# A change to a kernel

A Trainium2 kernel in raw Bass. Each change is traced through the code before it is run; then its result is given, and at the end why.

## The inputs

From the reference program:

~~~python
kernel_name = 'mk_perceiver_d1_seqx_r2_258c3a'
~~~

The reference program's inputs, by name, type and shape:

~~~text
x: float32 [16, 64, 512]
ctx_1024: float32 [16, 1601, 512]
mask_BxSxS2_ik1: int32 [16, 64, 1601]
L0_xattn_gamma: float32 [512]
L0_xattn_beta: float32 [512]
L0_attn_W_qkv: float32 [1536, 512]
L0_attn_W_out: float32 [512, 512]
L0_ffn_router_w: float32 [8, 512]
L0_ffn_expert_w1: float32 [8, 2048, 512]
L0_ffn_expert_w2: float32 [8, 512, 2048]
~~~

## The kernel

This version passes the check below. Parts that the changes do not touch are left out, as marked.

~~~python
from contextlib import ExitStack
import concourse.bass as bass
from concourse import mybir
ALU = mybir.AluOpType
ACT = mybir.ActivationFunctionType
AX = mybir.AxisListType
F32 = mybir.dt.float32
F32R = mybir.dt.float32r
I32 = mybir.dt.int32
P = 128
BATCH, SEQ, D = 16, 64, 512
T = 1601
TILES = BATCH * SEQ // P
KC = D // P
BLK = 512
CHUNKS = -(-T // P)
T_REST = T - (CHUNKS - 1) * P
NBLK = -(-T // BLK)
EXPERTS, FFN = 8, 2048
FB = FFN // BLK
FC = FFN // P
WB, WBLK = 2 * FB, KC * BLK
# ... lines 23 to 25 left out
ROOM = TOKENS // P + 1
PLACES = EXPERTS * ROOM
ROW = 16
WIDTHS = (288, 320, 288, 272, 256, 248, 240, 240)
MORE = 15
WIDEST = max(WIDTHS)
KINDS = WIDTHS + (P,)
LAG = 2
RING = 4
UP_BANKS = 3
TURN = 7
# ... lines 37 to 43 left out
C_ID, C_TRI, C_ONE, C_ME, C_SPARE, C_EXP = 0, P, 2 * P, 3 * P, 3 * P + 1, 3 * P + 2
# ... lines 45 to 50 left out
RESTS = 3
LAST = TILES - 1
def fill_order():
# ... lines 54 to 56 left out
    for kind in ("xq", "rest0", "rest1", "qr"):
# ... lines 58 to 61 left out
    for kind in ("xq", "rest0", "rest1"):
        yield kind, 1, 0
    for r in range(1, TILES):
        for n in range(NBLK):
            yield "p", r - 1, n
        for kind, t in (("logit", r - 3), ("xn", r - 2), ("qr", r), ("rank", r - 3), ("g", r - 2), ("s", r - 2),
                        ("u", r - 2), ("pt", r - 2), ("out", r - 2), ("xq", r + 1), ("rest0", r + 1),
                        ("rest1", r + 1), ("xr", r - 2)):
            if 0 <= t < TILES:
# ... lines 71 to 80 stand in the diff
def by_act(kind, t, n):
    if kind == "xn":
# ... lines 83 to 85 left out
def filled_at(kind, t, n=0):
    return FILL[kind, t, n] + 1
def copied_at(kind, t, n=0):
    i = FILL[kind, t, n]
    return ACTS[i], ACTS[:i + 1].count(ACTS[i])
def bank_at(kind, t, n=0):
    return NBLK + FILL[kind, t, n] % BANKS
def bank_before(kind, t, n=0):
    i = FILL[kind, t, n]
    return copied_at(*FILLS[i - BANKS]) if i >= BANKS else None
def scored_at(j, blk):
    return j * (NBLK - 1) + blk + 1
def summed_at(j, blk):
    return j * NBLK + PV_ORDER.index(blk) + 1
class Steps:
    def __init__(self, engine, semaphore):
        self.engine, self.semaphore, self.before, self.n = engine, semaphore, 0, 0
# ... lines 103 to 106 left out
    def enter(self, turn, per_turn):
        self.start = self.before + self.n
        self.before, self.n, self.per_turn = turn * per_turn + self.start, 0, per_turn
    def leave(self, turns):
        assert self.n == self.per_turn, self.n
        self.before, self.n = self.start + turns * self.per_turn, 0
def tiles_in(width):
# ... lines 114 to 119 stand in the diff
PER_TURNED_TILE = [len(tiles_in(width)) * int(width > 2 * P) for width in KINDS]
class Window:
    def __init__(self, kind, turn=None):
        self.kind, self.turn, self.width = kind, turn, KINDS[kind]
        self.tiles = tiles_in(self.width)
        self.turned = self.width > 2 * P
        self.par, self.ring = kind % 2, kind % 3
    def at(self, per_window, k=0):
        base = sum(per_window[:self.kind]) + k
        return base if self.turn is None else self.turn * per_window[self.kind] + base
STATIC = [Window(kind) for kind in range(EXPERTS)]
def block_due(w, c):
    if c % 2:
        return None
    if c < 8:
        return w, 4 + c // 2
# ... lines 136 to 141 stand in the diff
    same = [v for v in STATIC[:w.kind] if not v.turned and (w.turned or v.par == w.par)]
    return same[-1].at(PER_TILE, len(same[-1].tiles)) if same else 0
def build(nc, x, ctx_in, ctx_turned, mask, gamma, beta, w_qkv, w_out, w_router, w1, w2, consts, acc):
    tokens_x = nc.dram_tensor("tokens_x", (TOKENS + P, D), F32, kind="Internal").ap()
    slots_m = nc.dram_tensor("slots_m", (PLACES * P, ROW), F32, kind="Internal").ap()
    with ExitStack() as stack:
        def sb(name, shape, dt=F32):
            return stack.enter_context(nc.sbuf_tensor(name, shape, dt))
        def sem(name):
            return stack.enter_context(nc.semaphore(name))
        res = sb("res", [P, TILES * D])
        cst = sb("cst", [P, C_END])
        small = sb("small", [P, 64])
        route = sb("route", [P, 1400])
        zeros = sb("zeros", [P, D])
# ... lines 157 to 164 stand in the diff
        yT = sb("yT", [P, KC, WIDEST])
# ... lines 166 to 174 stand in the diff
        hid = sb("hid", [P, 2, WIDEST])
        sb("arena_end", [P, 392])
        def view(at, *dims):
            n = 1
            for d in dims:
                n *= d
            a = arena[:, at:at + n]
            if len(dims) == 2:
                a = a.rearrange("p (a b) -> p a b", a=dims[0])
            if len(dims) == 3:
                a = a.rearrange("p (a b c) -> p a b c", a=dims[0], b=dims[1])
            return a
        ident = cst[:, C_ID:C_ID + P]
# ... lines 188 to 197 left out
        xn = arena[:, 4096:4608]
        xnT = view(4608, KC, P)
        gT = view(5120, KC, P)
        uu = arena[:, 5632:6144]
        xr = [arena[:, 6144 + i * D:6144 + (i + 1) * D] for i in range(2)]
        xrT = view(7168, KC, P)
# ... lines 204 to 206 left out
        mask_sb = arena[:, 8192:8192 + T].bitcast(I32)
        bound = arena[:, 9793:9793 + T]
        prob = arena[:, 11394:11394 + T]
# ... lines 210 to 215 stand in the diff
        probT = view(37888, CHUNKS, P)
        xqT = view(39552, KC, P)
        xq = arena[:, 40064:40064 + D]
# ... lines 219 to 222 left out
        rest = [view(42632 + i * 2 * D, 2, D) for i in range(RESTS)]
        yb = [yb_space[:, i * D:(i + 1) * D] for i in range(2)]
        xg = [rows_space[:, t, :] for t in range(3)]
        xT_parts = [[xT[:, par, part, :].rearrange("p (k t) -> p k t", k=KC) for part in range(2)] for par in range(2)]
# ... lines 227 to 231 left out
        var, half = small[:, 9:10], small[:, 18:19]
# ... lines 233 to 236 left out
        at = [0]
        def rt(*dims):
            n = dims[0] * (dims[1] if len(dims) == 2 else 1)
            a = route[:, at[0]:at[0] + n]
            at[0] += n
            return a.rearrange("p (a b) -> p a b", a=dims[0]) if len(dims) == 2 else a
        logit, logit2, tmp, rank = rt(EXPERTS), rt(EXPERTS), rt(EXPERTS), rt(EXPERTS)
# ... lines 244 to 247 left out
        cum = [rt(EXPERTS) for _ in range(TILES + 1)]
        best, low, posf, token = rt(TOP_K), rt(1), rt(TOP_K), rt(1)
        ratio = [rt(1) for _ in range(2)]
# ... lines 251 to 257 stand in the diff
        order_f, count_p, over, lots, base = (rt(EXPERTS) for _ in range(5))
        step_order, step_base, ends = rt(EXPERTS), rt(EXPERTS), rt(EXPERTS + 1)
        over_i, lots_i = rt(EXPERTS).bitcast(I32), rt(EXPERTS).bitcast(I32)
# ... lines 261 to 264 left out
        more_e, more_at = rt(MORE).bitcast(I32), rt(MORE).bitcast(I32)
        assert at[0] <= 1400
        ps = stack.enter_context(nc.psum_tensor("ps", [P, 8 * BLK], F32))
        def bank(i, n=1):
            return ps[:, i * BLK:(i + n) * BLK]
# ... lines 270 to 275 stand in the diff
        v_own, p_own = sem("v_own"), sem("p_own")
        xq_ready = sem("xq_ready")
        filled = sem("filled")
        copied = {True: sem("copied_by_act"), False: sem("copied_by_dve")}
        scored = sem("scored")
# ... lines 281 to 284 left out
        pv_block = sem("pv_block")
# ... lines 286 to 300 left out
        order_ready, more_ready = sem("order_ready"), sem("more_ready")
        row_steps = sem("row_steps")
        m_here = sem("m_here")
        x_here = [sem(f"x_here{t}") for t in range(3)]
        raw_here = [sem(f"raw_here{j}") for j in range(WB)]
        w_high_ready, w_ready = sem("w_high_ready"), sem("w_ready")
        x_turned, x_high_ready, x_ready = sem("x_turned"), sem("x_high_ready"), sem("x_ready")
        up_done, gelu_done = sem("up_done"), sem("gelu_done")
        h_high_ready, h_ready = sem("h_high_ready"), sem("h_ready")
# ... lines 310 to 316 stand in the diff
        def load_block(eng, e, j):
            w, n = (w2, j // 2) if j % 2 else (w1, j // 2)
            eng.dma_start(w_raw[j], w[bass.ds(e, 1), :, n * WBLK:(n + 1) * WBLK].rearrange("o p n -> p (o n)")
                          ).then_inc(raw_here[j], 16)
        def wait_past(eng, semaphore, value):
            if not isinstance(value, int) or value > 0:
                eng.wait_ge(semaphore, value)
        def tile_of(j):
            return res[:, j * D:(j + 1) * D]
        def runs(j):
            return 0 <= j < TILES
        def carry_waits(dve):
            dve.memset(small[:, 20:21], 0.0)
        def carry_pool_waits(pool, own, column=22):
# ... lines 331 to 335 left out
        def wait_copied(eng, kind, t, n=0):
            act, count = copied_at(kind, t, n)
            eng.wait_ge(copied[act], count)
# ... lines 339 to 350 stand in the diff
                for b in range(2):
                    sp.dma_start(rest[p % RESTS][0:T_REST, b, :], ctx_in[2 * p + b, (CHUNKS - 1) * P:T, :]
                                 ).then_inc(rest_here[p % RESTS], 16)
            def load_turned(p, blk):
                if p >= 1:
                    sp.wait_ge(scored, scored_at(p - 1, blk))
# ... lines 357 to 363 left out
            def store_sum(t):
                act, count = copied_at("out", t)
                sp.wait_ge(copied[act], count)
                sp.dma_start(acc[t * P:(t + 1) * P, :], tile_of(t)).then_inc(acc_set, 16)
            def store_token(t):
                sp.wait_ge(xn2_ready, t + 1)
                sp.dma_start(tokens_x[t * P:(t + 1) * P, :], xr[t % 2]).then_inc(x_out[t % 2], 16)
            sp.dma_start(res[:, 0:D], x[0:P, :]).then_inc(x_in, 16)
            sp.dma_start(raw_q, w_qkv[:, 0:WBLK].rearrange("p (k h) -> p k h", k=KC)).then_inc(wq_in, 16)
            sp.dma_start(raw_k, w_qkv[:, WBLK:2 * WBLK].rearrange("p (k h) -> p k h", k=KC)).then_inc(wk_in, 16)
# ... lines 374 to 380 left out
            sp.dma_start(raw_v, w_qkv[:, 2 * WBLK:].rearrange("p (k h) -> p k h", k=KC)).then_inc(wv_in, 16)
# ... lines 382 to 385 left out
            sp.dma_start(slots_m.rearrange("(p s) d -> p s d", p=P), nobody).then_inc(zero_out, 16)
            sp.dma_start(tokens_x[TOKENS:TOKENS + P, :], zeros[:]).then_inc(zero_out, 16)
            sp.dma_start(acc[TOKENS:TOKENS + P, :], zeros[:]).then_inc(acc_set, 16)
# ... lines 389 to 397 left out
            for r in range(1, TILES):
                if runs(r + 1):
# ... lines 400 to 419 stand in the diff
                store_token(t)
            sp.wait_ge(acc_set, 16 * (TILES + 1))
            for par in range(2):
                sp.wait_ge(x_out[par], 16 * (TILES // 2))
            sp.wait_ge(order_ready, 1)
            for w in STATIC[1:]:
                e = sp.value_load(order_i[0:1, w.kind:w.kind + 1], min_val=0, max_val=EXPERTS - 1)
                before = STATIC[w.kind - 1]
                for f in range(FB):
                    sp.wait_ge(up_done, before.at(PER_CHUNK, 4 * f + 4))
                    load_block(sp, e, 2 * f)
                    sp.wait_ge(down_done, before.at(PER_CHUNK, 4 * f + 4))
# ... lines 432 to 445 stand in the diff
            def bounds(p):
                pool.wait_ge(mask_in, p * 16 + 16)
# ... lines 448 to 450 left out
                pool.tensor_scalar(bound, mask_sb, 0, MASKED - LIMIT, ALU.is_equal, ALU.mult).then_inc(bound_ready, 1)
            def add_bias(j):
                pool.wait_ge(xq_ready, j + 1)
                carry_pool_waits(pool, own)
                pool.tensor_tensor(tile_of(j), tile_of(j), bet, ALU.add).then_inc(biased, 1)
# ... lines 456 to 460 left out
            def send(t):
                par = t % 2
# ... lines 463 to 470 left out
            pool.iota(row_no, pattern=[[1, PLACES]], base=0, channel_multiplier=PLACES).then_inc(row_counted, 1)
# ... lines 472 to 485 left out
            for t in range(LAST - 2, TILES):
                send(t)
# ... lines 488 to 511 stand in the diff
            pool.wait_ge(order_ready, 1)
            for w in STATIC[1:]:
                fetch(w, pool.value_load(row_i[0:1, w.kind:w.kind + 1], min_val=0, max_val=(EXPERTS - 1) * ROOM * P))
                if w.kind == 2:
# ... lines 516 to 534 stand in the diff
            def open_fill(kind, t, n=0):
                if (prev := bank_before(kind, t, n)) is not None:
# ... lines 537 to 539 left out
            def turn_weights(kind, raw, hc):
                o = open_fill(kind, 0, hc)
                for k in range(KC):
                    mm = pe.transpose(o[:, k * P:(k + 1) * P], raw[:, k, hc * P:(hc + 1) * P], ident)
                mm.then_inc(filled, 1)
            def fold(kind, left, right):
                for m in range(KC):
                    o = open_fill(kind, 0, m)
                    for hc in range(KC):
                        mm = pe.matmul(o, left[:, hc, m * P:(m + 1) * P], right[:, hc, :],
                                       start=(hc == 0), stop=(hc == KC - 1))
                    mm.then_inc(filled, 1)
            def turn_rows(kind, t, rows):
                o = open_fill(kind, t)
                for k in range(KC):
                    mm = pe.transpose(o[:, k * P:(k + 1) * P], rows[:, k * P:(k + 1) * P], ident)
                mm.then_inc(filled, 1)
# ... lines 557 to 559 left out
            def turn_rest(p):
                pe.wait_ge(rest_here[p % RESTS], p // RESTS * 32 + 32)
                for b in range(2):
# ... lines 563 to 566 left out
                    mm.then_inc(filled, 1)
            def scores(p, blk):
# ... lines 569 to 573 left out
                for k in range(KC):
                    for b in range(2):
                        mm = pe.matmul(bank(blk)[64 * b:64 * b + 64, :], xqT[:, k, 64 * b:64 * b + 64],
                                       ctxT[blk][:, b, k, :], start=(k == 0), stop=(k == KC - 1))
                mm.then_inc(scored, 1)
            def rest_scores(p):
                wait_copied(pe, "rest1", p)
                o = open_fill("qr", p)
                for k in range(KC):
                    for b in range(2):
                        mm = pe.matmul(o[64 * b:64 * b + 64, 0:T_REST], xqT[:, k, 64 * b:64 * b + 64],
                                       ctxT_rest[:, b, k, :], start=(k == 0), stop=(k == KC - 1))
                mm.then_inc(filled, 1)
            def turn_prob(j):
                pe.wait_ge(exp_done, j + 1)
                for n, blk in enumerate(PV_ORDER):
                    o = open_fill("p", j, n)
                    for c in range(4 * blk, min(4 * blk + 4, CHUNKS)):
                        m = P if c < CHUNKS - 1 else T_REST
                        rows = prob_by_row[:, blk, c % 4, :] if blk < NBLK - 1 else prob[:, c * P:T]
                        mm = pe.transpose(o[0:m, (c % 4) * P:(c % 4 + 1) * P], rows, ident)
                    mm.then_inc(filled, 1)
            def sums(j, blk):
                n = PV_ORDER.index(blk)
# ... lines 598 to 604 stand in the diff
                chunks = range(4 * blk, min(4 * blk + 4, CHUNKS))
# ... lines 606 to 612 stand in the diff
                mm.then_inc(pv_block, 1)
            def turn_first(t):
                pe.wait_ge(xn_ready, t + 1)
                turn_rows("xn", t, xn)
            def keys(t):
                wait_copied(pe, "xn", t)
                o = open_fill("g", t)
                for hc in range(KC):
                    for k in range(KC):
                        mm = pe.matmul(o[:, hc * P:(hc + 1) * P], scores_w[:, k, hc * P:(hc + 1) * P], xnT[:, k, :],
                                       start=(k == 0), stop=(k == KC - 1))
                mm.then_inc(filled, 1)
            def own_scores(t):
                wait_copied(pe, "g", t)
                o = open_fill("s", t)
                for k in range(KC):
                    mm = pe.matmul(o[:, 0:P], gT[:, k, :], xnT[:, k, :], start=(k == 0), stop=(k == KC - 1))
                mm.then_inc(filled, 1)
            def values(t):
                wait_copied(pe, "xn", t)
                o = open_fill("u", t)
                for k in range(KC):
                    mm = pe.matmul(o, xnT[:, k, :], values_w[:, k, :], start=(k == 0), stop=(k == KC - 1))
                mm.then_inc(filled, 1)
            def turn_own_probs(t):
                wait_copied(pe, "s", t)
                o = open_fill("pt", t)
                pe.transpose(o[:, 0:P], pr, ident).then_inc(filled, 1)
            def weigh(t):
                wait_copied(pe, "pt", t)
                wait_copied(pe, "u", t)
                o = open_fill("out", t)
                pe.matmul(o, prT, uu, start=True, stop=True).then_inc(filled, 1)
            def turn_second(t):
                pe.wait_ge(xn2_ready, t + 1)
                turn_rows("xr", t, xr[t % 2])
            def router(t):
                wait_copied(pe, "xr", t)
                if t == 0:
                    pe.wait_ge(rw_in, 16)
                o = open_fill("logit", t)
                for k in range(KC):
                    mm = pe.matmul(o[:, 0:EXPERTS], xrT[:, k, :], rw_sb[:, k, :], start=(k == 0), stop=(k == KC - 1))
                mm.then_inc(filled, 1)
            def ranks(t):
                par = t % 2
                pe.wait_ge(picked, t + 1)
                o = open_fill("rank", t)[:, 0:EXPERTS]
                pe.matmul(o, before_me, both[par], start=True, stop=False)
                pe.matmul(o, ones, cum[t], start=False, stop=True).then_inc(filled, 1)
# ... lines 663 to 722 left out
            turn_first(LAST - 1)
            sums(LAST, PV_ORDER[2])
# ... lines 725 to 745 stand in the diff
            pe.matmul(bank(6)[:, 0:EXPERTS], ones, cum[TILES], start=True, stop=True).then_inc(count_done, 1)
# ... lines 747 to 755 stand in the diff
                if t == 0:
                    pe.wait_ge(yT_by_act, w.at(PER_TURNED, 2))
                    pe.wait_ge(yT_by_dve, w.at(PER_TURNED, 2))
                else:
                    pe.wait_ge(y_ready, w.at(PER_TILE, t))
                for d in range(KC):
                    mm = pe.transpose(bank(TURN)[0:m, d * P:(d + 1) * P], yT[:, d, a:a + m], ident)
                mm.then_inc(y_turned, 1)
            def up(w, c):
# ... lines 765 to 767 left out
                if c == 0:
                    pe.wait_ge(x_ready, w.at(PER_TILE, len(w.tiles)))
                if c >= UP_BANKS:
                    pe.wait_ge(gelu_done, w.at(PER_CHUNK, c - UP_BANKS + 1))
                else:
                    wait_past(pe, gelu_done, w.at(PER_CHUNK, 0))
# ... lines 774 to 780 left out
                mm.then_inc(up_done, 1)
            def down(w, c):
                f, q = divmod(c, 4)
                pe.wait_ge(h_ready, w.at(PER_CHUNK, c + 1))
# ... lines 785 to 800 left out
                else:
                    cols = slice(q * BLK, (q + 1) * BLK)
                    for t, (a, m) in enumerate(w.tiles):
# ... lines 804 to 806 left out
                        mm = pe.matmul(o, h_low[:, a:a + m], high[:, cols], start=False, stop=final)
                mm.then_inc(down_done, 1)
            for t in range(len(STATIC[0].tiles)):
                turn_x(STATIC[0], t)
            for w in STATIC:
                last = STATIC[w.kind - 1] if w.kind else None
                then = STATIC[w.kind + 1] if w.kind + 1 < EXPERTS else None
                for c in range(FC):
# ... lines 815 to 819 left out
                    if c in (3, 5, 7) and last and last.turned and (c - 3) // 2 < len(last.tiles):
                        turn_y(last, (c - 3) // 2)
                    if c in (9, 11, 13) and then and (c - 9) // 2 < len(then.tiles):
# ... lines 823 to 842 stand in the diff
                act.wait_ge(filled, filled_at(kind, t, n))
                o = bank(bank_at(kind, t, n))
                act.copy(dst, shown(o) if shown else o).then_inc(copied[True], 1)
            def by_chunk(o):
                return o.rearrange("p (k t) -> p k t", k=KC)
            def copy_query(p):
                act.wait_ge(filled, filled_at("xq", p))
                act.mul(xqT, by_chunk(bank(bank_at("xq", p))), SCALE).then_inc(copied[True], 1)
# ... lines 851 to 863 left out
            def own_exps(t):
                act.wait_ge(top_ready, t + 1)
                if t == 0:
                    act.wait_ge(pr_clear, 1)
                else:
                    act.wait_ge(filled, filled_at("pt", t - 1))
                o = bank(bank_at("s", t))
                for b in range(2):
                    q = slice(64 * b, 64 * b + 64)
                    e = nc.scalar.activation(pr[q, 64 * b:64 * b + 64], o[q, 64 * b:64 * b + 64], ACT.Exp,
                                             bias=own_negtop[q, :], scale=SCALE, accum_out=own_sum[q, :])
                e.then_inc(copied[True], 1)
            def gate_exp(t):
                act.wait_ge(picked, t + 1)
                nc.scalar.activation(ratio[t % 2], ratio[t % 2], ACT.Exp).then_inc(ratio_ready, 1)
            def split_high(w, j):
                act.wait_ge(raw_here[j], w.at([1] * len(KINDS), 1) * 16)
                act.copy(w_high[j], w_raw[j]).then_inc(w_high_ready, 1)
# ... lines 882 to 899 left out
            for r in range(1, TILES):
# ... lines 901 to 913 left out
                if runs(r - 2):
                    copy_fill("xr", r - 2, xrT, shown=by_chunk)
            copy_probs(LAST)
            copy_fill("xn", LAST - 1, xnT, shown=by_chunk)
# ... lines 918 to 935 stand in the diff
                wait_past(act, h_ready, w.at(PER_CHUNK, c - 1))
                nc.scalar.activation(hid[:, c % 2, 0:w.width], bank(c % UP_BANKS)[:, 0:w.width], ACT.Gelu).then_inc(gelu_done, 1)
            def high_h(w, c):
                act.wait_ge(gelu_done, w.at(PER_CHUNK, c + 1))
                wait_past(act, down_done, w.at(PER_CHUNK, c - RING + 1))
                act.copy(h_ring[:, c % RING, 0, 0:w.width], hid[:, c % 2, 0:w.width]).then_inc(h_high_ready, 1)
# ... lines 942 to 948 stand in the diff
                wait_past(act, y_turned, w.at(PER_TURNED_TILE))
                for d in range(2):
                    act.copy(yT[:, d, 0:w.width], bank(UP_BANKS + d)[:, 0:w.width]).then_inc(yT_by_act, 1)
# ... lines 952 to 954 left out
            for w in STATIC:
                last = STATIC[w.kind - 1] if w.kind else None
                then = STATIC[w.kind + 1] if w.kind + 1 < EXPERTS else None
                for c in range(FC):
# ... lines 959 to 962 left out
                    if (due := block_due(w.kind, c)):
# ... lines 964 to 980 stand in the diff
            def rsqrt_start(v, variance):
                own.then_next(dve.tensor_scalar(v, variance, EPS, None, ALU.add))
# ... lines 983 to 1000 left out
            def copy_fill(kind, n, dst):
                dve.wait_ge(filled, filled_at(kind, 0, n))
                dve.tensor_copy(dst, bank(bank_at(kind, 0, n))).then_inc(copied[False], 1)
# ... lines 1004 to 1046 left out
            def tops(t):
                dve.wait_ge(filled, filled_at("s", t))
                o = bank(bank_at("s", t))
                for b in range(2):
                    q = slice(64 * b, 64 * b + 64)
                    own.then_next(dve.tensor_reduce(own_top[q, :], o[q, 64 * b:64 * b + 64], AX.X, ALU.max))
                dve.tensor_scalar(own_negtop, own_top, -SCALE, None, ALU.mult).then_inc(top_ready, 1)
            def copy_pt(t):
                wait_copied(dve, "s", t)
                own.then_next(dve.reciprocal(own_inv, own_sum))
                dve.wait_ge(filled, filled_at("pt", t))
                dve.tensor_copy(prT, bank(bank_at("pt", t))[:, 0:P]).then_inc(copied[False], 1)
            def second_norm(t):
                dve.wait_ge(filled, filled_at("out", t))
                dve.scalar_tensor_tensor(out=tile_of(t), in0=bank(bank_at("out", t)), scalar=own_inv,
                                         in1=tile_of(t), op0=ALU.mult, op1=ALU.add).then_inc(copied[False], 1)
                wait_copied(dve, "out", t)
                if t >= 2:
                    dve.wait_ge(filled, filled_at("xr", t - 2))
                    dve.wait_ge(x_out[t % 2], t // 2 * 16)
                normalize(xr[t % 2], tile_of(t)).then_inc(xn2_ready, 1)
# ... lines 1068 to 1070 left out
                dve.tensor_copy(logit, bank(bank_at("logit", t))[:, 0:EXPERTS]).then_inc(copied[False], 1)
# ... lines 1072 to 1090 left out
                dve.tensor_tensor(rank, bank(bank_at("rank", t))[:, 0:EXPERTS], room_row, ALU.add).then_inc(copied[False], 1)
# ... lines 1092 to 1103 left out
            def split_low(w, j):
                dve.wait_ge(w_high_ready, w.at(PER_BLOCK, j + 1))
                dve.tensor_tensor(w_low[j], w_raw[j], w_high[j].bitcast(F32), ALU.subtract).then_inc(w_ready, 1)
# ... lines 1107 to 1127 left out
            for r in range(1, TILES):
# ... lines 1129 to 1135 left out
                if runs(r - 2):
                    tops(r - 2)
                    copy_pt(r - 2)
                    second_norm(r - 2)
# ... lines 1140 to 1159 stand in the diff
            own.then_next(dve.scalar_tensor_tensor(out=key, in0=count, scalar=float(EXPERTS), in1=expert_key,
                                                   op0=ALU.mult, op1=ALU.subtract))
# ... lines 1162 to 1172 left out
            dve.tensor_scalar(row_i, order_f, float(ROOM * P), None, ALU.mult).then_inc(order_ready, 1)
            def count_more():
# ... lines 1175 to 1202 left out
                dve.tensor_scalar(more_at, more_f, base[:, 0:1], float((PLACES - 1) * P), ALU.add, ALU.min
                                  ).then_inc(more_ready, 1)
            def low_h(w, c):
                dve.wait_ge(h_high_ready, w.at(PER_CHUNK, c + 1))
                dve.tensor_tensor(h_ring[:, c % RING, 1, 0:w.width], hid[:, c % 2, 0:w.width],
                                  h_ring[:, c % RING, 0, 0:w.width].bitcast(F32), ALU.subtract).then_inc(h_ready, 1)
# ... lines 1209 to 1215 stand in the diff
                wait_past(dve, y_turned, w.at(PER_TURNED_TILE))
                for d in range(2, KC):
                    dve.tensor_copy(yT[:, d, 0:w.width], bank(UP_BANKS + d)[:, 0:w.width]).then_inc(yT_by_dve, 1)
            def gate(w, t):
                a, m = w.tiles[t]
                if w.turned:
                    dve.wait_ge(y_turned, w.at(PER_TURNED_TILE, t + 1))
                    y = bank(TURN)[0:m, :]
# ... lines 1224 to 1236 stand in the diff
            for w in STATIC:
                last = STATIC[w.kind - 1] if w.kind else None
                then = STATIC[w.kind + 1] if w.kind + 1 < EXPERTS else None
                for c in range(FC):
# ... lines 1241 to 1249 left out
                    if c in (3, 5, 7) and last and last.turned and (c - 3) // 2 < len(last.tiles):
                        gate(last, (c - 3) // 2)
                    if c in (9, 11, 13) and then and (c - 9) // 2 < len(then.tiles):
# ... lines 1253 to 1271 stand in the diff
    import concourse.bacc as bacc
    from concourse.bass_utils import run_bass_kernel_spmd
# ... lines 1274 to 1305 left out
~~~

## The check

Each version is built for the chip and then run in the instruction-level simulator with its race detector on. The run must end, and the outputs must be finite and agree with the reference within bounds. A version can fail by a data race, a semaphore race, a deadlock, NaN or inf, wrong values, a read of memory that it has not written, or a refusal by the build. The simulator fills memory that was never written with NaN and refuses most reads of bytes that still belong to an earlier tile.

## Change 1, to the kernel above

~~~diff
--- before.py
+++ after.py
@@ -71,10 +71,10 @@
                 yield kind, t, 0
     for n in range(NBLK):
         yield "p", LAST, n
-    for kind, t in (("logit", LAST - 2), ("xn", LAST - 1), ("rank", LAST - 2), ("g", LAST - 1), ("u", LAST - 1),
-                    ("s", LAST - 1), ("xn", LAST), ("g", LAST), ("pt", LAST - 1), ("s", LAST), ("out", LAST - 1),
-                    ("u", LAST), ("pt", LAST), ("xr", LAST - 1), ("out", LAST), ("logit", LAST - 1), ("xr", LAST),
-                    ("logit", LAST), ("rank", LAST - 1), ("rank", LAST)):
+    for kind, t in (("logit", LAST - 2), ("xn", LAST - 1), ("rank", LAST - 2), ("g", LAST - 1), ("s", LAST - 1),
+                    ("u", LAST - 1), ("pt", LAST - 1), ("xn", LAST), ("out", LAST - 1), ("g", LAST), ("s", LAST),
+                    ("u", LAST), ("xr", LAST - 1), ("pt", LAST), ("logit", LAST - 1), ("out", LAST),
+                    ("rank", LAST - 1), ("xr", LAST), ("logit", LAST), ("rank", LAST)):
         yield kind, t, 0
 FILLS = list(fill_order())
 FILL = {key: i for i, key in enumerate(FILLS)}
@@ -114,6 +114,7 @@
     return [(a, min(P, width - a)) for a in range(0, width, P)]
 PER_CHUNK = [FC] * len(KINDS)
 PER_BLOCK = [WB] * len(KINDS)
+PER_WINDOW = [1] * len(KINDS)
 PER_TILE = [len(tiles_in(width)) for width in KINDS]
 PER_THIRD = [[int(len(tiles_in(width)) > t) for width in KINDS] for t in range(3)]
 PER_TURNED = [2 * int(width > 2 * P) for width in KINDS]
@@ -136,6 +137,13 @@
     return (w + 1, c // 2 - 4) if w + 1 < EXPERTS else None
 def yb_of(w, t):
     return (w.at(PER_TILE, t)) % 2 if w.turn is None else 0
+def adds_before(w, half):
+    if w.turn is None:
+        return (w.at(PER_TILE) + 1 - half) // 2
+    return STATIC_ADDS[half] + (w.turn if half == 0 else 0)
+STATIC_ADDS = [(sum(PER_TILE[:EXPERTS]) + 1 - half) // 2 for half in range(2)]
+def turn_bank(w, t):
+    return TURN if w.kind or t == 0 else UP_BANKS + t - 1
 def y_bank(w, t):
     return UP_BANKS + 2 * w.par + t
 def y_free(w):
@@ -157,8 +165,8 @@
         row_no = sb("row_no", [P, PLACES], I32)[:]
         with nc.sbuf_tensor("arena", [P, 45704], F32) as arena:
             pass
-        with (nc.sbuf_tensor("before_b", [P, 13312], F32), nc.sbuf_tensor("w_raw_b", [P, 2, WBLK], F32) as w_raw_b,
-              nc.sbuf_tensor("before_a", [P, 8192], F32), nc.sbuf_tensor("w_raw_a", [P, 6, WBLK], F32) as w_raw_a):
+        with (nc.sbuf_tensor("before_raw", [P, 13312], F32), nc.sbuf_tensor("w_raw_a", [P, 6, WBLK], F32) as w_raw_a,
+              nc.sbuf_tensor("w_raw_b", [P, 2, WBLK], F32) as w_raw_b):
             pass
         high_c = sb("high_c", [P, 2, WBLK], F32R)
         h_ring = sb("h_ring", [P, RING, 2, WIDEST], F32R)
@@ -166,9 +174,9 @@
         sb("gap", [P, 256])
         high_a = sb("high_a", [P, 2, WBLK], F32R)
         yb_space = sb("yb_space", [P, 2 * D])
+        low_a = sb("low_a", [P, 6, WBLK], F32R)
         low_b = sb("low_b", [P, 2, WBLK], F32R)
         high_b = sb("high_b", [P, 4, WBLK], F32R)
-        low_a = sb("low_a", [P, 6, WBLK], F32R)
         rows_space = sb("rows_space", [P, 3, D])
         sb("rows_end", [P, 128])
         xT = sb("xT", [P, 2, 2, KC * WIDEST], F32R)
@@ -210,6 +218,7 @@
         prob_by_row = prob[:, 0:T - T_REST].rearrange("q (b p c) -> q b c p", p=P, c=BLK // P)
         ctxb = [view(13312 + i * 4096, 2, 4, D) for i in range(NBLK - 1)]
         ctxT = [view(25600 + i * 4096, 2, KC, BLK) for i in range(NBLK - 1)]
+        ctxb_last = [view(25600 + i * 4096, 2, 4, D) for i in range(NBLK - 1)]
         raw_q, raw_k = [view(17408 + i * WBLK, KC, D) for i in range(2)]
         turned_q, turned_k = [view(21504 + i * WBLK, KC, D) for i in range(2)]
         raw_v, raw_out, turned_v = raw_q, raw_k, turned_q
@@ -251,7 +260,7 @@
         pos = [rt(TOP_K).bitcast(I32) for _ in range(2)]
         meta = [rt(TOP_K, ROW) for _ in range(2)]
         meta_i = [m.bitcast(I32) for m in meta]
-        ahead = [[rt(ROW) for _ in range(3)] for _ in range(3)]
+        ahead = [rt(3, ROW) for _ in range(3)]
         room_row, capacity = rt(EXPERTS), rt(EXPERTS)
         count, key, place = rt(EXPERTS), rt(EXPERTS), rt(EXPERTS)
         pairs, pairs2 = rt(EXPERTS, EXPERTS), rt(EXPERTS, EXPERTS)
@@ -270,6 +279,7 @@
         x_in, x1_in, x_rest_in, cst_in, gb_in = sem("x_in"), sem("x1_in"), sem("x_rest_in"), sem("cst_in"), sem("gb_in")
         wq_in, wk_in, wv_in, wo_in, rw_in = sem("wq_in"), sem("wk_in"), sem("wv_in"), sem("wo_in"), sem("rw_in")
         ctx_here = [sem(f"ctx_here{b}") for b in range(NBLK - 1)]
+        ctx_last_here = [sem(f"ctx_last_here{b}") for b in range(NBLK - 1)]
         ctxT_here = [sem(f"ctxT_here{b}") for b in range(NBLK - 1)]
         rest_here = [sem(f"rest_here{i}") for i in range(RESTS)]
         mask_in = sem("mask_in")
@@ -310,7 +320,7 @@
         down_done = sem("down_done")
         yT_by_act, yT_by_dve = sem("yT_by_act"), sem("yT_by_dve")
         y_turned, y_ready = sem("y_turned"), sem("y_ready")
-        added = sem("added")
+        added = [sem(f"added{half}") for half in range(2)]
         block = stack.enter_context(nc.Block())
         def in_use(eng):
             return eng.value_load(used[0:1, :], min_val=0, max_val=MORE)
@@ -339,12 +349,14 @@
         @block.sync
         def _(sp):
             def load_ctx(p, blk):
-                if p >= 1:
+                if p == LAST:
+                    sp.wait_ge(scored, scored_at(LAST, blk))
+                elif p >= 1:
                     sp.wait_ge(pv_block, summed_at(p - 1, blk))
                 for b in range(2):
-                    sp.dma_start(ctxb[blk][:, b, :, :],
+                    sp.dma_start((ctxb_last if p == LAST else ctxb)[blk][:, b, :, :],
                                  ctx_in[2 * p + b, blk * BLK:(blk + 1) * BLK, :].rearrange("(p c) d -> p c d", p=P)
-                                 ).then_inc(ctx_here[blk], 16)
+                                 ).then_inc((ctx_last_here if p == LAST else ctx_here)[blk], 16)
             def load_rest(p):
                 if p >= RESTS:
                     sp.wait_ge(pv_block, summed_at(p - RESTS, NBLK - 1))
@@ -400,20 +412,22 @@
                     for blk in range(NBLK - 1):
                         load_turned(r + 1, blk)
                 for blk in range(NBLK - 1):
-                    if r == LAST:
-                        sp.wait_ge(scored, scored_at(LAST, blk))
-                        load_block(sp, 0, 2 * blk)
-                        load_block(sp, 0, 2 * blk + 1)
-                    if blk == NBLK - 2 and runs(r - 2):
+                    if r < LAST and blk == NBLK - 2 and runs(r - 2):
                         store_sum(r - 2)
                     load_ctx(r, blk)
                     if blk == 0 and runs(r + 2):
                         load_mask(r + 2)
                         load_rest(r + 2)
+                if r == LAST:
+                    for blk in range(NBLK - 1):
+                        sp.wait_ge(pv_block, summed_at(LAST - 1, blk))
+                        load_block(sp, 0, 2 * blk)
+                        load_block(sp, 0, 2 * blk + 1)
+                    store_sum(r - 2)
                 if runs(r - 2):
                     store_token(r - 2)
+            sp.wait_ge(pv_block, summed_at(LAST, 0))
             for j in range(6, WB):
-                sp.wait_ge(pv_block, summed_at(LAST, 0))
                 load_block(sp, 0, j)
             for t in (LAST - 1, LAST):
                 store_sum(t)
@@ -432,14 +446,15 @@
                     load_block(sp, e, 2 * f + 1)
             sp.wait_ge(more_ready, 1)
             more = in_use(sp)
-            with sp.Fori(0, MORE) as i:
-                with sp.If(more > i):
-                    w = Window(EXPERTS, i)
-                    e = sp.value_load(more_e[0:1, bass.ds(i, 1)], min_val=0, max_val=EXPERTS - 1)
-                    sp.wait_ge(up_done, w.at(PER_CHUNK))
-                    sp.wait_ge(down_done, w.at(PER_CHUNK))
-                    for j in range(WB):
-                        load_block(sp, e, j)
+            with sp.If(more > 0):
+                with sp.Fori(0, MORE) as i:
+                    with sp.If(more > i):
+                        w = Window(EXPERTS, i)
+                        e = sp.value_load(more_e[0:1, bass.ds(i, 1)], min_val=0, max_val=EXPERTS - 1)
+                        sp.wait_ge(up_done, w.at(PER_CHUNK))
+                        sp.wait_ge(down_done, w.at(PER_CHUNK))
+                        for j in range(WB):
+                            load_block(sp, e, j)
         @block.gpsimd
         def _(pool):
             own = Steps(pool, p_own)
@@ -488,24 +503,27 @@
             places_kept(TILES)
             rows = Steps(pool, row_steps)
             def fetch(w, row):
-                for t, (a, m) in enumerate(w.tiles):
-                    pool.dma_start(ahead[w.ring][t][0:m, :], slots_m[bass.ds(row + a, m), :]).then_inc(m_here, 16)
+                n = len(w.tiles)
+                pool.dma_start(ahead[w.ring][:, 0:n, :], slots_m[bass.ds(row, n * P), :].rearrange("(t p) d -> p t d", p=P)
+                               ).then_inc(m_here, 16)
                 wait_past(pool, x_turned, w.at(PER_TILE))
-                pool.wait_ge(m_here, w.at(PER_TILE, len(w.tiles)) * 16)
+                pool.wait_ge(m_here, w.at(PER_WINDOW, 1) * 16)
                 for t, (a, m) in enumerate(w.tiles):
                     carry_pool_waits(pool, rows, 27)
                     pool.indirect_dma_start(
                         out=xg[t][0:m, :], out_offset=None, in_=tokens_x,
-                        in_offset=bass.IndirectOffsetOnAxis(ap=ahead[w.ring][t].bitcast(I32)[0:m, 1:2], axis=0)
+                        in_offset=bass.IndirectOffsetOnAxis(ap=ahead[w.ring][:, t, :].bitcast(I32)[0:m, 1:2], axis=0)
                     ).then_inc(x_here[t], 16)
             def add(w):
+                for half in range(2):
+                    wait_past(pool, added[half], adds_before(w, half) * 16)
                 for t, (a, m) in enumerate(w.tiles):
                     pool.wait_ge(y_ready, w.at(PER_TILE, t + 1))
                     carry_pool_waits(pool, own)
                     pool.indirect_dma_start(
-                        out=acc, out_offset=bass.IndirectOffsetOnAxis(ap=ahead[w.ring][t].bitcast(I32)[0:m, 1:2], axis=0),
-                        in_=yb[yb_of(w, t)][0:m, :], in_offset=None, compute_op=ALU.add).then_inc(added, 16)
-                    pool.wait_ge(added, w.at(PER_TILE, t + 1) * 16)
+                        out=acc, out_offset=bass.IndirectOffsetOnAxis(ap=ahead[w.ring][:, t, :].bitcast(I32)[0:m, 1:2],
+                                                                      axis=0),
+                        in_=yb[yb_of(w, t)][0:m, :], in_offset=None, compute_op=ALU.add).then_inc(added[yb_of(w, t)], 16)
             for par in range(2):
                 pool.wait_ge(x_out[par], 16 * (TILES // 2))
             fetch(STATIC[0], 0)
@@ -516,19 +534,23 @@
                     pool.wait_ge(acc_set, 16 * (TILES + 1))
                 if w.kind >= 2:
                     add(STATIC[w.kind - 2])
+            pool.wait_ge(more_ready, 1)
+            more = in_use(pool)
             add(STATIC[-2])
             add(STATIC[-1])
-            pool.wait_ge(more_ready, 1)
-            more = in_use(pool)
-            with pool.Fori(0, MORE) as i:
-                own.enter(i, 1)
-                rows.enter(i, 1)
-                with pool.If(more > i):
-                    w = Window(EXPERTS, i)
-                    fetch(w, pool.value_load(more_at[0:1, bass.ds(i, 1)], min_val=0, max_val=(PLACES - 1) * P))
-                    add(w)
-                own.leave(MORE)
-                rows.leave(MORE)
+            with pool.If(more > 0):
+                with pool.Fori(0, MORE) as i:
+                    own.enter(i, 1)
+                    rows.enter(i, 1)
+                    with pool.If(more > i):
+                        w = Window(EXPERTS, i)
+                        fetch(w, pool.value_load(more_at[0:1, bass.ds(i, 1)], min_val=0, max_val=(PLACES - 1) * P))
+                        add(w)
+                        pool.wait_ge(added[0], (adds_before(w, 0) + 1) * 16)
+                    own.leave(MORE)
+                    rows.leave(MORE)
+            for half in range(2):
+                pool.wait_ge(added[half], STATIC_ADDS[half] * 16)
         @block.tensor
         def _(pe):
             att_ps = bank(NBLK - 1)
@@ -598,7 +620,9 @@
                 if n == 0 and j >= 1:
                     pe.wait_ge(att_read, j)
                 wait_copied(pe, "p", j, n)
-                if blk < NBLK - 1:
+                if blk < NBLK - 1 and j == LAST:
+                    pe.wait_ge(ctx_last_here[blk], 32)
+                elif blk < NBLK - 1:
                     pe.wait_ge(ctx_here[blk], j * 32 + 32)
                 else:
                     pe.wait_ge(rest_here[j % RESTS], j // RESTS * 32 + 32)
@@ -606,7 +630,8 @@
                 for c in chunks:
                     m = P if c < CHUNKS - 1 else T_REST
                     for b in range(2):
-                        rows = ctxb[blk][:, b, c % 4, :] if blk < NBLK - 1 else rest[j % RESTS][0:T_REST, b, :]
+                        here = ctxb_last if j == LAST else ctxb
+                        rows = here[blk][:, b, c % 4, :] if blk < NBLK - 1 else rest[j % RESTS][0:T_REST, b, :]
                         mm = pe.matmul(att_ps[64 * b:64 * b + 64, :], probT[0:m, c, 64 * b:64 * b + 64], rows,
                                        start=(n == 0 and c == chunks[0]),
                                        stop=(n == NBLK - 1 and c == chunks[-1]))
@@ -725,21 +750,21 @@
             ranks(LAST - 2)
             sums(LAST, PV_ORDER[3])
             keys(LAST - 1)
+            own_scores(LAST - 1)
             values(LAST - 1)
-            own_scores(LAST - 1)
+            turn_own_probs(LAST - 1)
             turn_first(LAST)
+            weigh(LAST - 1)
             keys(LAST)
-            turn_own_probs(LAST - 1)
             own_scores(LAST)
-            weigh(LAST - 1)
             values(LAST)
+            turn_second(LAST - 1)
             turn_own_probs(LAST)
-            turn_second(LAST - 1)
+            router(LAST - 1)
             weigh(LAST)
-            router(LAST - 1)
+            ranks(LAST - 1)
             turn_second(LAST)
             router(LAST)
-            ranks(LAST - 1)
             ranks(LAST)
             for kind, t, n in FILLS[-BANKS:]:
                 wait_copied(pe, kind, t, n)
@@ -747,9 +772,11 @@
             def turn_x(w, t):
                 a, m = w.tiles[t]
                 pe.wait_ge(x_here[t], w.at(PER_THIRD[t], 1) * 16)
-                wait_past(pe, x_ready, w.at(PER_TILE, t))
+                if w.kind:
+                    pe.wait_ge(x_ready, w.at(PER_TILE, t))
+                o = bank(turn_bank(w, t))
                 for k in range(KC):
-                    mm = pe.transpose(bank(TURN)[:, k * P:k * P + m], xg[t][0:m, k * P:(k + 1) * P], ident[0:m, 0:m])
+                    mm = pe.transpose(o[:, k * P:k * P + m], xg[t][0:m, k * P:(k + 1) * P], ident[0:m, 0:m])
                 mm.then_inc(x_turned, 1)
             def turn_y(w, t):
                 a, m = w.tiles[t]
@@ -823,20 +850,22 @@
                         if c == 9 and last and last.turned:
                             pe.wait_ge(y_ready, last.at(PER_TILE, len(last.tiles)))
                         turn_x(then, (c - 9) // 2)
+                if w.kind == 1:
+                    pe.wait_ge(more_ready, 1)
+                    more = in_use(pe)
             for c in range(FC - LAG, FC):
                 down(STATIC[-1], c)
-            pe.wait_ge(more_ready, 1)
-            more = in_use(pe)
-            with pe.Fori(0, MORE) as i:
-                with pe.If(more > i):
-                    w = Window(EXPERTS, i)
-                    turn_x(w, 0)
-                    for c in range(FC):
-                        up(w, c)
-                        if c >= LAG:
-                            down(w, c - LAG)
-                    for c in range(FC - LAG, FC):
-                        down(w, c)
+            with pe.If(more > 0):
+                with pe.Fori(0, MORE) as i:
+                    with pe.If(more > i):
+                        w = Window(EXPERTS, i)
+                        turn_x(w, 0)
+                        for c in range(FC):
+                            up(w, c)
+                            if c >= LAG:
+                                down(w, c - LAG)
+                        for c in range(FC - LAG, FC):
+                            down(w, c)
         @block.scalar
         def _(act):
             def copy_fill(kind, t, dst, n=0, shown=None):
@@ -918,18 +947,18 @@
             gate_exp(LAST - 2)
             for j in range(2):
                 split_high(STATIC[0], j)
+            copy_fill("g", LAST - 1, gT, shown=by_chunk)
+            own_exps(LAST - 1)
+            copy_fill("u", LAST - 1, uu)
             act.wait_ge(pv_block, NBLK * TILES)
-            split_high(STATIC[0], 2)
-            copy_fill("g", LAST - 1, gT, shown=by_chunk)
-            copy_fill("u", LAST - 1, uu)
-            own_exps(LAST - 1)
             copy_fill("g", LAST, gT, shown=by_chunk)
             own_exps(LAST)
             copy_fill("u", LAST, uu)
             copy_fill("xr", LAST - 1, xrT, shown=by_chunk)
+            split_high(STATIC[0], 2)
+            gate_exp(LAST - 1)
+            copy_fill("xr", LAST, xrT, shown=by_chunk)
             split_high(STATIC[0], 3)
-            copy_fill("xr", LAST, xrT, shown=by_chunk)
-            gate_exp(LAST - 1)
             gate_exp(LAST)
             def gelu(w, c):
                 act.wait_ge(up_done, w.at(PER_CHUNK, c + 1))
@@ -942,7 +971,7 @@
             def high_x(w, t):
                 a, m = w.tiles[t]
                 act.wait_ge(x_turned, w.at(PER_TILE, t + 1))
-                act.copy(xT_parts[w.par][0][:, :, a:a + m], bank(TURN).rearrange("p (k t) -> p k t", k=KC)[:, :, 0:m]
+                act.copy(xT_parts[w.par][0][:, :, a:a + m], bank(turn_bank(w, t)).rearrange("p (k t) -> p k t", k=KC)[:, :, 0:m]
                          ).then_inc(x_high_ready, 1)
             def keep_y(w):
                 act.wait_ge(down_done, w.at(PER_CHUNK, FC))
@@ -964,17 +993,19 @@
                         split_high(STATIC[due[0]], due[1])
                     if c in (9, 11, 13) and then and (c - 9) // 2 < len(then.tiles):
                         high_x(then, (c - 9) // 2)
-            act.wait_ge(more_ready, 1)
-            more = in_use(act)
-            with act.Fori(0, MORE) as i:
-                with act.If(more > i):
-                    w = Window(EXPERTS, i)
-                    for j in range(WB):
-                        split_high(w, j)
-                    high_x(w, 0)
-                    for c in range(FC):
-                        gelu(w, c)
-                        high_h(w, c)
+                if w.kind == 1:
+                    act.wait_ge(more_ready, 1)
+                    more = in_use(act)
+            with act.If(more > 0):
+                with act.Fori(0, MORE) as i:
+                    with act.If(more > i):
+                        w = Window(EXPERTS, i)
+                        for j in range(WB):
+                            split_high(w, j)
+                        high_x(w, 0)
+                        for c in range(FC):
+                            gelu(w, c)
+                            high_h(w, c)
         @block.vector
         def _(dve):
             own = Steps(dve, v_own)
@@ -1140,20 +1171,22 @@
                 attended(r - 1)
                 first_norm(r - 1)
             route_first(LAST - 2)
+            for j in range(2):
+                split_low(STATIC[0], j)
             route_second(LAST - 2)
             attended(LAST)
+            tops(LAST - 1)
             first_norm(LAST)
-            tops(LAST - 1)
+            copy_pt(LAST - 1)
             dve.wait_ge(filled, filled_at("xn", LAST))
             dve.tensor_copy(xnT, bank(bank_at("xn", LAST)).rearrange("p (k t) -> p k t", k=KC)).then_inc(copied[False], 1)
-            copy_pt(LAST - 1)
+            second_norm(LAST - 1)
             tops(LAST)
-            second_norm(LAST - 1)
             copy_pt(LAST)
+            route_first(LAST - 1)
             second_norm(LAST)
-            route_first(LAST - 1)
+            route_second(LAST - 1)
             route_first(LAST)
-            route_second(LAST - 1)
             route_second(LAST)
             dve.wait_ge(count_done, 1)
             own.then_next(dve.tensor_copy(count, bank(6)[:, 0:EXPERTS]))
@@ -1209,7 +1242,7 @@
             def low_x(w, t):
                 a, m = w.tiles[t]
                 dve.wait_ge(x_high_ready, w.at(PER_TILE, t + 1))
-                dve.tensor_tensor(xT_parts[w.par][1][:, :, a:a + m], bank(TURN).rearrange("p (k t) -> p k t", k=KC)[:, :, 0:m],
+                dve.tensor_tensor(xT_parts[w.par][1][:, :, a:a + m], bank(turn_bank(w, t)).rearrange("p (k t) -> p k t", k=KC)[:, :, 0:m],
                                   xT_parts[w.par][0][:, :, a:a + m].bitcast(F32), ALU.subtract).then_inc(x_ready, 1)
             def keep_y(w):
                 dve.wait_ge(down_done, w.at(PER_CHUNK, FC))
@@ -1224,13 +1257,13 @@
                 else:
                     dve.wait_ge(down_done, w.at(PER_CHUNK, FC))
                     y = bank(y_bank(w, t))[0:m, :]
-                dve.wait_ge(m_here, w.at(PER_TILE, len(w.tiles)) * 16)
+                dve.wait_ge(m_here, w.at(PER_WINDOW, 1) * 16)
                 if w.turn is None:
-                    wait_past(dve, added, (w.at(PER_TILE, t) - 1) * 16)
+                    wait_past(dve, added[yb_of(w, t)], w.at(PER_TILE, t) // 2 * 16)
                 else:
-                    dve.wait_ge(added, w.at(PER_TILE) * 16)
-                dve.tensor_scalar(yb[yb_of(w, t)][0:m, :], y, ahead[w.ring][t][0:m, 0:1], None, ALU.mult).then_inc(y_ready, 1)
-            for j in range(4):
+                    dve.wait_ge(added[0], adds_before(w, 0) * 16)
+                dve.tensor_scalar(yb[yb_of(w, t)][0:m, :], y, ahead[w.ring][0:m, t, 0:1], None, ALU.mult).then_inc(y_ready, 1)
+            for j in range(2, 4):
                 split_low(STATIC[0], j)
             for t in range(len(STATIC[0].tiles)):
                 low_x(STATIC[0], t)
@@ -1253,19 +1286,21 @@
                         low_x(then, (c - 9) // 2)
                 if w.kind == 0:
                     count_more()
+                if w.kind == 1:
+                    dve.wait_ge(more_ready, 1)
+                    more = in_use(dve)
             for t in range(len(STATIC[-1].tiles)):
                 gate(STATIC[-1], t)
-            dve.wait_ge(more_ready, 1)
-            more = in_use(dve)
-            with dve.Fori(0, MORE) as i:
-                with dve.If(more > i):
-                    w = Window(EXPERTS, i)
-                    for j in range(WB):
-                        split_low(w, j)
-                    low_x(w, 0)
-                    for c in range(FC):
-                        low_h(w, c)
-                    gate(w, 0)
+            with dve.If(more > 0):
+                with dve.Fori(0, MORE) as i:
+                    with dve.If(more > i):
+                        w = Window(EXPERTS, i)
+                        for j in range(WB):
+                            split_low(w, j)
+                        low_x(w, 0)
+                        for c in range(FC):
+                            low_h(w, c)
+                        gate(w, 0)
 def kernel(x, ctx_1024, mask_BxSxS2_ik1, L0_xattn_gamma, L0_xattn_beta, L0_attn_W_qkv, L0_attn_W_out,
            L0_ffn_router_w, L0_ffn_expert_w1, L0_ffn_expert_w2):
     import numpy as np
~~~

### Trace

1. Hunks in order.
- fill_order tail: the last 20 fills are reordered.
- PER_WINDOW, adds_before, STATIC_ADDS and turn_bank are new.
- w_raw_a/w_raw_b and low_a/low_b/high_b change places in the arena.
- ctxb_last aliases ctxT; ctx_last_here is new.
- `ahead` becomes three [P,3,ROW] tiles.
- `added` becomes two semaphores.
- SP: last context loads, block loads, store_sum and an `If(more > 0)`.
- Pool: one slot DMA per window, no wait after each add, end waits.
- PE: sums(LAST) source, tail order, turn_x banks, earlier `more`.
- ACT/DVE: tail order, early split_low(0..1), turn_bank reads, gate waits.

2. Arena layout. high_c takes 0..4096, h_ring 2560 words to 6656, yT 1280 to 7936, gap to 8192, high_a to 12288, yb_space to 13312. Now low_a covers 13312..25600, low_b 25600..29696, high_b 29696..37888. w_raw_a starts at 13312 and w_raw_b at 25600. Do raw and low still coincide, so that `w_low[j] = w_raw[j] - w_high[j]` works in place? Both pairs match, as both did at 25600 and 13312 before. rows_space still begins at 37888. The w_raw/w_high lists are left out, but their parts keep sizes and pairing.

3. ctxb_last[blk] is at 25600+4096*blk, exactly ctxT[blk]. Is ctxT[blk] still being read? `sp.wait_ge(scored, scored_at(LAST, blk))` follows the last score matmul on it. PE reads after `ctx_last_here[blk]` reaches 32, and only two DMAs increment it. The data arrives whole.

4. Blocks 2*blk and 2*blk+1 land on 13312+4096*blk, the old ctxb[blk]. Its last reader is sums(LAST-1, blk), and SP waits summed_at(LAST-1, blk). Blocks 6 and 7 land on ctxb_last[0], behind summed_at(LAST, 0). high_b covers ctxb_last[1] and [2]; split_high(2) and (3) stand after `act.wait_ge(pv_block, NBLK * TILES)`. Moving that wait past g, s and u of LAST-1 exposes gT, uu, pr and own_sum, all below 8192 or outside these ranges where printed.

5. Fill order against PE (L = LAST): rank L-2, g, s, u, pt of L-1, xn L, out L-1, g, s, u of L, xr L-1, pt L, logit L-1, out L, rank L-1, xr L, logit L, rank L. The calls keys, own_scores, values, turn_own_probs, turn_first, weigh, keys, own_scores, values, turn_second, turn_own_probs, router, weigh, ranks, turn_second, router, ranks give the same list.

6. copied counts per engine. ACT copies g,s,u of L-1, g,s,u of L, xr L-1, xr L. DVE copies logit L-2, rank L-2, pt L-1, xn L, out L-1, pt L, logit L-1, out L, rank L-1, logit L, rank L. Both follow the fill order, given xn L on DVE (by_act is partly left out).

7. Can the tail stall? With four fill banks, pt L-1 waits rank L-2 copied. DVE reaches that after split_low(0..1), which needs ACT split_high(0..1), which needs raw_here, which needs only sums(LAST-1). gate_exp(L-2) needs `picked`, which must precede rank and so comes from route_first, already issued. xr L waits pt L copied; xr L copied sits behind gate_exp(L-1), fed by route_first(L-1), which DVE issues before second_norm(L). logit L-1 needs xr L-1 copied, and ACT needs nothing later for it. No cycle appears.

8. Shared small tiles in the tail: own_inv is read by second_norm(L-1) before copy_pt(L) rewrites it. own_exps(L) waits top_ready, after reciprocal(L-1) read own_sum. own_exps(L) waits `filled` of pt L-1 before rewriting pr. prT and uu are rewritten only after fills later than out L-1. xnT is rewritten after fill xn L, which PE issues after values(L-1).

9. turn_bank: kind 0 uses banks 7, 3, 4. Is bank 3 (att_ps) free? x_here needs every token stored, so xn2_ready of L, so attended(L) is over. Bank 4 is freed by `wait_copied` over the last fills; the count matmul uses bank 6. down(STATIC[0]) may write bank 3 only after up's `x_ready` for all three tiles. Kind 1 tile 0 waits x_ready 3. The dropped waits separate nothing any more.

10. Slot DMA: [P,n,ROW] from n*P rows; three tiles read 384 rows of an expert's ROOM*P, and slots_m is fully initialised. The dynamic case reads P rows up to PLACES*P. m_here rises 16 per window, and each window is waited before the next, so 16, 32, ... are unambiguous. Gate uses the same count. `ahead` still takes 144 columns.

11. added: PER_TILE is 3,3,3,3,2,2,2,2, total 20, so STATIC_ADDS is 10 and 10. Global tile g waits g//2 adds of its parity: tile 2 waits added[0] 16, tile 3 waits added[1] 16, tile 19 waits added[1] 144. At most one DMA per half is in flight, since y_ready for g follows the add of g-2. add(1), at tile 3, waits 2 and 1 adds. The dynamic window uses half 0, 10+turn, and waits its own add.

12. Two adds of one window may now overlap on acc. The Trainium skill's DMA page warns that accumulates on the same bytes lose updates. One window is one expert, so real tokens are distinct. Padding rows go to spare rows; tiles 1 and 2 could meet only if their padding shares a row, and the slot layout lines are left out. Different windows are ordered by adds_before. Whether the detector takes acc as a whole for an indirect write is not shown.

13. ahead ring: add(0) reads offsets from ahead[0], and fetch(3) follows with a DMA into ahead[0]. The removed `pool.wait_ge(added, ...)` used to order them. y_ready covers DVE's reads. The Trainium skill says the Pool cores compute SWDGE descriptors in software, so offsets are consumed at generation, and both instructions are on Pool's queue. It states no completion order for this pair, so this stays open, not closed.

14. `more`: more_ready comes from count_more after kind 0, and PE, ACT and DVE read it after kind 1. Pool reads it before add(STATIC[-2]). No producer depends on those waits. Skipping the whole loop when more is 0 drops only idle turns; the final Pool waits of 160 on each half are reachable either way.

15. Weighing: layout, counts, banks and tail order agree. The riskiest changes are the unordered pair in step 13 and the overlapping accumulates in step 12; either would show as a data race. The context reload over ctxT is closed by `scored_at(LAST, blk)`. The forecast leans to a pass, with a data race as the alternative.

Verdict before the run: it passes the check (chance of passing: 66 in 100).

### Result

The version failed with a data race.

~~~text
RaceCondition: Single-core race (core 0)
WRITE(route) without proper synchronization with prior op READ(route) that updates added1 to 16, but this WRITE only waited on added1 >= 0. The current op is SDMA packets on SWDGE queue 0 (qPoolDynamic) engines 0,1,2,3,4,5,6,7,8,9,10,11,12,13,14,15 (#31 on engine 0).
Prior Instruction I-902 :  PL DMACopy out=[dt.float32@out_0_set:[[512, 1152], [1, 512]]] in=[dt.float32@yb_space_set+512:[[1024, 128], [1, 512]], dt.int32@route_set+261:[[1400, 128], [1, 1]], R[Pool_last_index_900]] queue=qPoolDynamic mode=Copy oob_is_err=True cce_op=AluOpType.add single_packet=False ant_dge_precooked=False  update:S[added1]+=16
Current Instruction I-922 :  PL DMACopy out=[dt.float32@route_set+244:[[1400, 128], [16, 3], [1, 16]], R64[Pool_bcreg0_lo:Pool_bcreg0_hi]] in=[dt.float32@slots_m_set:R[Pool_tmp_920][[16, 128], [2048, 3], [1, 16]], R64[Pool_bcreg0_lo:Pool_bcreg0_hi]] queue=qPoolDynamic mode=Copy oob_is_err=True cce_op=AluOpType.bypass single_packet=False ant_dge_precooked=False  update:S[m_here]+=16
~~~

## Trying a fix

Step 13 left this pair open. I-902 is the add of tile 1 of window 0, whose offset column at route+261 lies in `ahead[0]`; I-922 is the slot DMA of `fetch(STATIC[3], ...)` into `ahead[0]` at route+244, issued with added1 waited only to 0.

~~~diff
--- before.py
+++ after.py
@@ -505,4 +505,7 @@
             def fetch(w, row):
                 n = len(w.tiles)
+                if w.turn is None and w.kind >= 3:
+                    for half in range(2):
+                        pool.wait_ge(added[half], adds_before(STATIC[w.kind - 2], half) * 16)
                 pool.dma_start(ahead[w.ring][:, 0:n, :], slots_m[bass.ds(row, n * P), :].rearrange("(t p) d -> p t d", p=P)
                                ).then_inc(m_here, 16)
~~~

`adds_before(STATIC[w.kind - 2], half)` counts every add through window `w.kind - 3`; for kind 3 that is 32 and 16, all issued already, so no deadlock arises. Turn 0 is covered by the waits in `add(STATIC[-1])`, later turns by their own wait. Adds inside one window still overlap. The remaining risk is a hidden race in later windows, in the overlapping adds on `acc` or in the loop. A pass is likely. Chance of passing: 84 in 100.

The patched version passed the check.

The run confirms that the wait ahead of the slot DMA cures the race; the patched version was not run on a chip. The wait names just the adds whose offsets lie in the tile about to be overwritten. It gives up the overlap of the adds of window `w.kind - 3` with the slot load of `fetch(w)` and the gathers behind it. Adds inside one window still overlap, and the check accepts them.

## Why change 1 failed

The rule is the message's: an indirect DMA's read of its offsets lasts until its semaphore update. Before the change, `pool.wait_ge(added, w.at(PER_TILE, t + 1) * 16)` in `add` held Pool until each accumulate was complete. Chip harm is unclear: the Trainium skill's DMA page has Q7 cores building SWDGE descriptors, and no run shows when the offsets are read.

The trace in hindsight. Step 13 reached the exact pair and named the removed wait. Its "offsets are consumed at generation" was an inference, and it left the pair open; step 15 counted it as a mere possibility. The printed code settles the missing order: with `kind % 3`, the added waits in `add(w)` cover only windows before w, while fetch(w+3) overwrites window w's own offsets, and Pool has no wait on `added` between the two. DVE's waits on `added` reach Pool through `y_ready`, but they never cover the last add of each half, and the add of tile 1 in the message is one of these. A data race should have been forecast.

Step 12 speaks of tiles 1 and 2 only; tiles 0 and 1 can overlap as well. The patched version keeps these overlapping accumulates and the check accepts them; whether padding rows collide on a chip was not run. The counts in step 11 (totals of 10 and 10, waits of 2 and 1 adds) recount correctly. Step 7 says that `raw_here` "needs only sums(LAST-1)", which is too narrow: SP issues those block loads after `load_ctx(LAST, blk)`, which waits for `scored_at(LAST, blk)` on every block. The reported race does not depend on this.

To carry over. When a completion wait after an indirect DMA is moved to the next use, check the next write to its offset tile as well as its data buffer. Some chain of waits, or an explicit drain on Pool, must place that write after the indirect DMA's completion; where the moved wait and the other waits give none, a wait or an explicit drain ahead of the write can supply it.
